# A change to a kernel

A Trainium2 kernel in raw Bass. Each change is traced through the code before it is run; then its result is given, and at the end why.

## The inputs

From the reference program:

~~~python
kernel_name = 'mk_perceiver_d2_seqx_r8_3d9806'
~~~

The reference program's inputs, by name, type and shape:

~~~text
x: float32 [32, 32, 128]
ctx_1024: float32 [32, 257, 128]
L0_attn_Wk: float32 [128, 128]
L0_attn_Wv: float32 [128, 128]
L0_attn_Wr: float32 [128, 128]
L0_attn_Wo: float32 [128, 128]
L0_attn_time_decay: float32 [128]
L0_attn_time_first: float32 [128]
L0_attn_time_mix_key: float32 [128]
L0_attn_time_mix_value: float32 [128]
L0_attn_time_mix_receptance: float32 [128]
L0_ffn_shared_up: float32 [512, 128]
L0_ffn_shared_gate: float32 [512, 128]
L0_ffn_shared_down: float32 [128, 512]
L0_ffn_routed_up: float32 [7, 512, 128]
L0_ffn_routed_gate: float32 [7, 512, 128]
L0_ffn_routed_down: float32 [7, 128, 512]
L0_ffn_router_w: float32 [7, 128]
L1_xattn_w1: float32 [128, 512]
L1_xattn_b1: float32 [512]
L1_xattn_w2: float32 [512, 128]
L1_xattn_b2: float32 [128]
L1_xattn_g1: float32 [128]
L1_xattn_beta1: float32 [128]
L1_xattn_g2: float32 [128]
L1_xattn_beta2: float32 [128]
L1_xattn_g3: float32 [128]
L1_xattn_beta3: float32 [128]
L1_attn_Wq: float32 [128, 128]
L1_attn_bq: float32 [128]
L1_attn_Wk: float32 [128, 128]
L1_attn_bk: float32 [128]
L1_attn_Wv: float32 [128, 128]
L1_attn_bv: float32 [128]
L1_attn_Wo: float32 [128, 128]
L1_attn_bo: float32 [128]
L1_attn_Whel: float32 [16, 64, 8]
L1_attn_bhel: float32 [16, 64]
L1_ffn_gate: float32 [128, 16]
L1_ffn_W1: float32 [16, 128, 256]
L1_ffn_b1: float32 [16, 256]
L1_ffn_W2: float32 [16, 256, 128]
L1_ffn_b2: float32 [16, 128]
~~~

## The kernel

This version passes the check below. Parts that the changes do not touch are left out, as marked.

~~~python
import math
from contextlib import ExitStack
import concourse.bass as bass
from concourse import mybir
F32 = mybir.dt.float32
F32R = mybir.dt.float32r
BF16 = mybir.dt.bfloat16
I32 = mybir.dt.int32
ALU = mybir.AluOpType
ACT = mybir.ActivationFunctionType
AX = mybir.AxisListType
P = 128
NSEQ, T, D = 32, 32, 128
NT = NSEQ * T // P
HT = NT // 2
HN = HT * P
SPT = P // T
SPH = SPT * HT
S = 257
EPS = 1e-5
NE0, FF0, TOP0 = 8, 512, 2
NE1, FF1, TOP1 = 16, 256, 3
FFD = 512
NH, HD, HP = 16, 8, 32
NEG = -1e38
# ... lines 26 to 37 stand in the diff
    for name, width in table:
        out[name] = (at, width)
        at += width
    return out, at
VEC_AT, VEC_W = offsets(VECS)
MAT_AT, MAT_W = offsets(MATS)
ROW_AT, ROW_W = offsets(ROWS)
CON_AT, CON_W = offsets(CONSTS)
def build(nc, d):
    with ExitStack() as ctx:
        def sb(name, shape, dt=F32):
            return ctx.enter_context(nc.sbuf_tensor(name, shape, dt))
        def sem(name):
            return ctx.enter_context(nc.semaphore(name))
        turn = [ctx.enter_context(nc.psum_tensor(f"turn{k}", [P, 512], F32)) for k in range(2)]
        pair = [ctx.enter_context(nc.psum_tensor(f"pair{k}", [P, 2, 512], F32)) for k in range(3)]
        bank = [turn[k][:, :] for k in range(2)] + [pair[k][:, j, :] for k in range(3) for j in range(2)]
        vec = sb("vec", [P, VEC_W])
        mat = sb("mat", [P, MAT_W])
        row = sb("row", [P, ROW_W])
        con = sb("con", [P, CON_W])
        selb = sb("selb", [3 * NE1, NE0 + 1 + NE1], BF16)
        mb2 = sb("mb2", [3 * NE1, D])
        identb = sb("identb", [P, P], BF16)
        zerob = sb("zerob", [P, P], BF16)
        cq, ck = sb("cq", [P, 1]), sb("ck", [P, 1])
        X = sb("X", [P, NT, D])
        Y = sb("Y", [P, NT, D])
        Y2b = sb("Y2b", [P, NT * D + 8])
        Y2 = Y2b[:, 0:NT * D].rearrange("p (t h) -> p t h", t=NT)
        YT = sb("YT", [P, NT * P])
        st = sb("st", [P, NT, 6])
        mv = sb("mv", [P, NT, 2])
# ... lines 71 to 77 stand in the diff
        arena_r = sb("arena_r", [P, NSEQ * (S + 2 * D)], F32R)
        zT = arena[:, 0:NSEQ * S].rearrange("p (b s) -> p b s", s=S)
        z = arena[:, NSEQ * S:NSEQ * (S + 2 * D)].rearrange("p (b c h) -> p b c h", c=2, h=D)
        zlast = sb("zlast", [SPT, NT, D])
        work = sb("work", [P, 18 * HN + 8])
        W0C, W1C = 3 * FF0, 2 * 2 * FF1
        yTh, yTl = sb("yTh", [P, NT * P], F32R), sb("yTl", [P, NT * P], F32R)
        gp, gq, gr = (sb(n, [P, NT, NE1]) for n in ("gp", "gq", "gr"))
        gs1 = sb("gs1", [P, NT])
        gpart = sb("gpart", [P, NT * 3 * NE1], BF16)
        g3b = sb("g3b", [3 * NE1, NT * P], BF16)
        wraw = sb("wraw", [P, W0C])
        wh = [sb(f"wh{k}", [P, W0C], F32R) for k in range(2)]
        wl = [sb(f"wl{k}", [P, W0C], F32R) for k in range(2)]
        xch = [sb(f"xch{k}", [P, HN], F32R) for k in range(2)]
        xcl = [sb(f"xcl{k}", [P, HN], F32R) for k in range(2)]
        ph = [sb(f"ph{k}", [P, HN], F32R) for k in range(2)]
        pl = [sb(f"pl{k}", [P, HN], F32R) for k in range(2)]
        def slot(k, n=1):
            return work[:, k * HN:(k + n) * HN]
        def vcol(name, k=0, n=1):
            return vec[:, VEC_AT[name][0] + k:VEC_AT[name][0] + k + n]
        def mcol(name, k=0, n=None):
            a, w = MAT_AT[name]
            return mat[:, a + k:a + k + (w if n is None else n)]
        def rcol(name):
            return row[:, ROW_AT[name][0]:ROW_AT[name][0] + D]
        def ccol(name):
            return con[:, CON_AT[name][0]:CON_AT[name][0] + CON_AT[name][1]]
        def half(buf, h):
            return buf[:, h * HT:(h + 1) * HT, :].rearrange("p t h -> p (t h)")
        def yt(h):
            return YT[:, h * HN:(h + 1) * HN]
        def blk(ap, i):
            return ap[:, i * P:(i + 1) * P]
        ident = ccol("ident")
        cprobs = lambda t: work[:, t * 260:t * 260 + S]
        clast = lambda t: work[:, 2100 + t * SPT:2100 + (t + 1) * SPT]
        cpT = lambda t: work[:, 2200 + t * 256:2200 + (t + 1) * 256]
        clastT = lambda t: work[0:SPT, 4300 + t * P:4300 + (t + 1) * P]
        rmix = lambda h, g: slot(3 * h + g)
        rexp = lambda h, k: slot(6 + 4 * h + k)
        mpo, mo, tdt = slot(14), slot(15), slot(16)
        run = [work[:, 17 * HN:18 * HN + 1], Y2b[:, 0:HN + 1], Y2b[:, HN + 2:2 * HN + 3]]
        rw = lambda h: rexp(h, 0)
        xc = slot(0)
        act_out, prod = [slot(1), slot(2)], [slot(3), slot(4), slot(9), slot(10)]
        moe_copy = lambda h: slot(5 + h)
        g3f = work[0:3 * NE1, 7 * HN:9 * HN]
        sprob, spT, smask = (lambda h: slot(11 + h)), (lambda h: slot(13 + h)), (lambda h: slot(15 + h))
        hid = lambda h: slot(4 * h, 4)
        HEL = [(u // 4, u % 4) for u in range(8)]
        aslot = lambda k: arena[:, k * HN:(k + 1) * HN]
        rot = lambda n: aslot(n % 8)
        dot_q, dot_k = (lambda u: aslot(8 + u % 2)), (lambda u, k: aslot(10 + 2 * k + u % 2))
        rslot = lambda k: arena_r[:, k * HN:(k + 1) * HN]
        qe_h, qe_l = (lambda h, w: rslot(22 + 4 * h + 2 * w)), (lambda h, w: rslot(23 + 4 * h + 2 * w))
        sq = lambda m: slot(4 + 2 * (m % 2), 2)
        n2 = lambda m: slot(8 + m % 2)
        sx, ex, ets = (lambda u: slot(10 + u % 2)), (lambda u: slot(12 + u % 2)), (lambda u: slot(14 + u % 2))
        oT = lambda h: slot(16)
        hsum, hm = (lambda u: hstat[:, 16 * (u % 2):16 * (u % 2) + 16]), hstat[:, 32:48]
        vb_at = [Y2b[:, 0:HN], Y2b[:, HN:2 * HN], arena[:, 30 * HN:31 * HN], arena[:, 31 * HN:32 * HN],
                 wraw[:, 0:HN], wraw[:, HN:2 * HN], wraw[:, 2 * HN:3 * HN], slot(17)]
        vb = lambda t: vb_at[t]
        def own_banks(rows):
            return pair[2][rows, :, :].rearrange("p j (i k t) -> p j i k t", i=2, k=2)[:, :, :, :, rows]
        def own_scores(u, p, rows):
# ... lines 146 to 152 stand in the diff
            return gpart[:, 0:NT * 3 * w].rearrange("p (t n) -> p t n", t=NT)
        x_loaded, con_loaded, par_loaded, zl_loaded = sem("x_loaded"), sem("con_loaded"), sem("par_loaded"), sem("zl_loaded")
        z_loaded = [sem(f"z_loaded{t}") for t in range(NT)]
        dve_step, act_step, pool_step = sem("dve_step"), sem("act_step"), sem("pool_step")
        const_ready = sem("const_ready")
        eps_ready, n_var, n_inv = sem("eps_ready"), sem("n_var"), sem("n_inv")
        tok_ready = sem("tok_ready")
        tr_done = sem("tr_done")
        feat_ready = sem("feat_ready")
        y_hi, y_lo = sem("y_hi"), sem("y_lo")
        c_scores, c_max, c_probs, c_last, c_ptr, c_pT, c_out, c_x = (
            sem("c_" + n) for n in ("scores", "max", "probs", "last", "ptr", "pT", "out", "x"))
        r_decay = sem("r_decay")
        r_ymix, r_mix, r_kvr, r_kv, r_er, r_max, r_arg, r_parg, r_exp, r_ev, r_rw, r_out = (
            sem("r_" + n) for n in ("ymix", "mix", "kvr", "kv", "er", "max", "arg", "parg", "exp", "ev", "rw", "out"))
        m_logits, m_shift, m_exp, m_parts, m_gT, m_g3 = (
# ... lines 169 to 175 stand in the diff
            sem("h_" + n) for n in ("s", "sxa", "sxd", "sub", "exp", "sum", "et", "ets", "pv", "o", "out", "x"))
        moe = [{n: sem(f"moe{k}_{n}") for n in (
            "wload", "whi", "wsplit", "gbc", "xcm", "xch", "xcp", "gate", "mm", "act", "mul", "hi", "prod", "down",
            "accdone", "copied", "back", "x")} for k in range(2)]
        stored = sem("stored")
        NF0, NF1 = FF0 // P, FF1 // P
        STEPS0 = [(k, h, f) for k in range(2) for h in range(2) for f in range(NF0)]
        STEPS1 = [(k, h, f) for k in range(4) for h in range(2) for f in range(NF1)]
        FREE0 = {"mul": 2, "prod": 4, "down": 2, "xcm": 2, "mm": 2 * NF0}
        FREE1 = {"mul": 2 * NF1, "prod": 4, "down": 4, "act": 4}
        WC = FF0
        WCH0, WCH1 = W0C // WC, W1C // WC
        ph4 = [b[:, 0:HN] for b in ph] + [b[:, W1C:W1C + HN] for b in wh]
        pl4 = [b[:, 0:HN] for b in pl] + [b[:, W1C:W1C + HN] for b in wl]
        def bodies(eng, n, body):
            with eng.Fori(0, n - 1) as i:
                body(i, False)
            body(n - 1, True)
        def own_wait(eng):
            eng.nop(nofuse=True)
        block = ctx.enter_context(nc.Block())
        @block.sync
        def _(sp):
            xv = d["x"].rearrange("(t p) h -> p t h", p=P)
            sp.dma_start(X[:, :, :], xv).then_inc(x_loaded, 16)
            sp.dma_start(con[:, :], d["con"]).then_inc(con_loaded, 16)
            sp.dma_start(zlast[:, :, :], d["zlast"]).then_inc(zl_loaded, 16)
            for t in range(NT):
                sp.dma_start(zT[:, SPT * t:SPT * t + SPT, :], d["zT"][t]).then_inc(z_loaded[t], 16)
                sp.dma_start(z[:, SPT * t:SPT * t + SPT, :, :], d["z"][t]).then_inc(z_loaded[t], 16)
            sp.dma_start(vec[:, :], d["vec"]).then_inc(par_loaded, 16)
            sp.dma_start(mat[:, :], d["mat"]).then_inc(par_loaded, 16)
            sp.dma_start(row[:, :], d["row"].to_broadcast([P, ROW_W])).then_inc(par_loaded, 16)
            sp.dma_start(mb2[:, :], d["mb2"]).then_inc(par_loaded, 16)
            for k, (w, cols, n) in enumerate(((d["w0"], W0C, NE0), (d["w1"], W1C, NE1 // 2))):
                m = moe[k]
                if k == 1:
                    sp.wait_ge(moe[0]["wsplit"], NE0 * WCH0)
                    sp.wait_ge(h_pv, len(HEL))
                sp.dma_start(wraw[:, 0:cols], w[0]).then_inc(m["wload"], 16)
                with sp.Fori(1, n) as e:
                    sp.wait_ge(m["wsplit"], (WCH0, WCH1)[k] * e)
                    sp.dma_start(wraw[:, 0:cols], w[bass.ds(e, 1), :, :].rearrange("e p n -> p (e n)"))\
                        .then_inc(m["wload"], 16)
            ov = d["out"].rearrange("(t p) h -> p t h", p=P)
            for h in range(2):
                sp.wait_ge(moe[1]["x"], h + 1)
                sp.dma_start(ov[:, h * HT:(h + 1) * HT, :], X[:, h * HT:(h + 1) * HT, :]).then_inc(stored, 16)
            sp.wait_ge(stored, 32)
        @block.tensor
        def _(pe):
            turns = [0]
            def turn4(src):
                n = turns[0]
                turns[0] += 1
                pe.wait_ge(tok_ready, n + 1)
                if n >= 2:
                    pe.wait_ge(feat_ready, n - 1)
                for i in range(HT):
                    last = pe.transpose(blk(bank[n % 2], i), src(i), ident)
                last.then_inc(tr_done, 1)
                return n + 1
            def mm3(out, ah, al, bh, bl, start, stop):
                pe.matmul(out, ah, bh, start=start, stop=False)
                pe.matmul(out, ah, bl, start=False, stop=False)
                return pe.matmul(out, al, bh, start=False, stop=stop)
            def cross(call):
                def scores(t):
                    u = NT * call + t
                    pe.wait_ge(z_loaded[t], 32)
                    if u >= 2:
                        pe.wait_ge(c_last, u - 1)
                    for j in range(SPT):
                        b = SPT * t + j
                        last = pe.matmul(bank[2 + u % 2][T * j:T * j + T, 0:S], YT[:, b * T:(b + 1) * T], zT[:, b, :],
                                         start=True, stop=True)
                    last.then_inc(c_scores, 1)
                def turn_probs(t):
                    u = NT * call + t
                    pe.wait_ge(c_last, u + 1)
                    if u >= 2:
                        pe.wait_ge(c_pT, u - 1)
                    b = bank[4 + u % 2]
                    for c in range(2):
                        pe.transpose(blk(b, c), blk(cprobs(t), c), ident)
                    pe.transpose(b[0:SPT, 2 * P:3 * P], clast(t), ident).then_inc(c_ptr, 1)
                def weigh(t):
                    u = NT * call + t
                    pe.wait_ge(c_pT, u + 1)
                    if u >= 2:
                        pe.wait_ge(c_x, u - 1)
                    o = bank[6 + u % 2]
                    pe.matmul(o[:, 0:D], clastT(t), zlast[:, t, :], start=True, stop=False, skip_group_check=True)
                    for j in range(SPT):
                        for c in range(2):
                            last = pe.matmul(o[T * j:T * j + T, 0:D], cpT(t)[:, c * P + T * j:c * P + T * j + T],
                                             z[:, SPT * t + j, c, :], start=False, stop=c == 1, skip_group_check=True)
                    last.then_inc(c_out, 1)
                scores(0)
                scores(1)
                for t in range(NT + 1):
                    if t < NT:
                        turn_probs(t)
                    if t + 2 < NT:
                        scores(t + 2)
                    if t >= 1:
                        weigh(t - 1)
            def route(name, ne, rows, call):
                for t in range(NT):
                    last = pe.matmul(bank[2][:, t * NE1:t * NE1 + ne], blk(YT, t), mcol(name), start=True, stop=True)
# ... lines 286 to 296 left out
            def turn_back(m):
                for h in range(2):
                    pe.wait_ge(m["copied"], h + 1)
                    for i in range(HT):
                        last = pe.transpose(blk(bank[2 + h], i), blk(moe_copy(h), i), ident)
                    last.then_inc(m["back"], 1)
            acc = [bank[6], bank[7]]
            def moe0():
# ... lines 305 to 312 left out
                def up(i, q, last=False):
# ... lines 314 to 320 left out
                    a, b = slice(f * P, (f + 1) * P), slice(FF0 + f * P, FF0 + (f + 1) * P)
# ... lines 322 to 328 left out
                def down(i, q):
                    k, h, f = STEPS0[q]
                    pe.wait_ge(m["prod"], len(STEPS0) * i + q + 1 + FREE0["prod"])
                    c = slice(2 * FF0 + f * P, 2 * FF0 + (f + 1) * P)
# ... lines 333 to 351 left out
            def moe1():
# ... lines 353 to 358 left out
                def up(i, q):
# ... lines 360 to 362 left out
                    if f == 0:
# ... lines 364 to 367 left out
                        pe.matmul(bank[h], selb[:, bass.ds(expert + (NE0 + 1), 1)].to_broadcast([3 * NE1, P]),
                                  g3b[:, cols], start=True, stop=True).then_inc(m["gbc"], 1)
                    pe.wait_ge(m["act"], base + q - 3 + FREE1["act"])
                    a = slice((k % 2) * 2 * FF1 + f * P, (k % 2) * 2 * FF1 + (f + 1) * P)
                    mm3(bank[2 + q % 4], wh[k // 2][:, a], wl[k // 2][:, a], yTh[:, cols], yTl[:, cols], True, True)\
                        .then_inc(m["mm"], 1)
                def down(i, q):
                    k, h, f = STEPS1[q]
                    pe.wait_ge(m["prod"], len(STEPS1) * i + q + 1 + FREE1["prod"])
                    c = slice((k % 2) * 2 * FF1 + FF1 + f * P, (k % 2) * 2 * FF1 + FF1 + (f + 1) * P)
# ... lines 378 to 386 left out
                bodies(pe, NE1 // 4, body)
                close(acc, 3 * NE1, m)
# ... lines 389 to 479 left out
            def rotate(u, w, j):
                h, g = HEL[u]
                n, pr = 4 * u + 2 * w + j, 2 * g + j
# ... lines 483 to 486 left out
                cols = slice((pr // 4) * 256, (pr // 4 + 1) * 256)
                for c in range(2):
                    o = bank[2 + n % 4][:, c * 256:(c + 1) * 256]
                    last = mm3(o, whel(wh, 2 * pr + c), whel(wl, 2 * pr + c), qe_h(h, w)[:, cols], qe_l(h, w)[:, cols],
# ... lines 491 to 509 left out
            def turn_weights(u):
# ... lines 511 to 516 left out
                for i in range(HT):
                    last = pe.transpose(blk(bank[0], i), blk(ex(u), i), ident)
# ... lines 519 to 531 left out
            def values(t, b):
                by_slot = mcol("WvT").rearrange("p (g s x) -> p s g x", g=4, s=4)
                for s in range(4):
                    for j in range(SPT):
                        c = (t * SPT + j) * T
                        last = pe.matmul(b[32 * s:32 * s + 32, 32 * j:32 * j + 32], YT[:, c:c + T], by_slot[:, s],
# ... lines 538 to 555 left out
            pe.wait_ge(h_w, 1)
# ... lines 557 to 599 left out
            route("gate", NE1, 3 * NE1, 1)
            moe1()
        @block.scalar
        def _(act):
# ... lines 604 to 637 left out
            act.activation(tdn[:, :], vcol("td"), ACT.Exp).then_inc(r_decay, 1)
            for h in range(2):
                copy_turned(yt(h))
                act.wait_ge(feat_ready, 2 + h + 1)
                for g, name in enumerate(("tmk", "tmv", "tmr")):
                    act.activation(rmix(h, g), yt(h), ACT.Copy, scale=vcol(name)).then_inc(r_ymix, 1)
# ... lines 644 to 683 left out
                    act.activation(ph[q % 2][:, :], prod[q % 4], ACT.Copy).then_inc(m["hi"], 1)
            m = moe[0]
            act.preload_act_table(ACT.Silu)
            for c in range(WCH0):
                weights_hi(m, 0, 0, c, None)
            act.wait_ge(m["xcm"], 1 + FREE0["xcm"])
            act.activation(xch[0][:, :], xc, ACT.Copy).then_inc(m["xch"], 1)
            bodies(act, NE0 // 2, body0)
            act.wait_ge(m["accdone"], 1)
            for h in range(2):
                act.activation(moe_copy(h), bank[6 + h], ACT.Copy).then_inc(m["copied"], 1)
            act.preload_act_table_set(LN_EXP)
            inverse_std(0, 1)
            for h in range(2):
                copy_turned(yt(h))
            for h in range(2):
                act.wait_ge(a_masked, h + 1)
                for i in range(HT):
                    t = h * HT + i
                    last = act.activation(blk(sprob(h), i), blk(smask(h), i), ACT.Exp, bias=nmx[:, t:t + 1],
                                          scale=scale, accum_out=ssum[:, t:t + 1])
                last.then_inc(a_prob, 1)
            for h in range(2):
                copy_turned(spT(h))
            inverse_std(0, 1)
            for h in range(2):
                copy_turned(yt(h))
            for t in range(NT):
                act.wait_ge(c_max, t + 1)
                act.activation(cprobs(t), bank[2 + t % 2][:, 0:S], ACT.Exp, bias=nmx[:, t:t + 1], scale=scale,
                               accum_out=ssum[:, t:t + 1]).then_inc(c_probs, 1)
            inverse_std(0, 1)
            for h in range(2):
                copy_turned(yt(h))
                for f in range(FFD // P):
                    u = h * (FFD // P) + f
                    act.wait_ge(f_h, u + 1)
                    act.activation(hid(h)[:, f * HN:(f + 1) * HN], bank[2 + u % 2], ACT.Relu,
                                   bias=vcol("db1", f)).then_inc(f_relu, 1)
            def squares(m):
                if m >= 2:
                    act.wait_ge(h_n2, m - 1)
                for j in range(2):
                    n = 2 * m + j
                    act.wait_ge(h_hel, n + 1)
                    for c in range(2):
                        at = j * HN + c * 256
                        last = act.activation(sq(m)[:, at:at + 256], bank[2 + n % 4][:, c * 256:(c + 1) * 256],
                                              ACT.Square, bias=hel_bias(n, c))
                    last.then_inc(h_sq, 1)
            def inverse(m):
                act.wait_ge(h_n2, m + 1)
                step(act.activation(n2(m), n2(m), ACT.Ln, scale=float(2 ** 20)))
                act.activation(n2(m), n2(m), ACT.Exp, scale=-0.5, bias=(cq, ck)[m % 2][:, :]).then_inc(h_inv, 1)
            def extract(u, p):
                act.wait_ge(h_s, 2 * u + p + 1)
                if u >= 2:
                    act.wait_ge(h_exp, u - 1)
                for j in (2, 3):
                    rows = slice(T * j, T * j + T)
                    last = act.activation(own_scores(u, p, rows), own_banks(rows), ACT.Copy)
                last.then_inc(h_sxa, 1)
            def prepare(h):
                copy_turned(yt(h))
                for w, name in enumerate(("bqE", "bkE")):
                    act.wait_ge(h_e, 2 * h + w + 1)
                    for g in range(2):
                        c = slice(g * 256, (g + 1) * 256)
                        last = act.activation(qe_h(h, w)[:, c], bank[6 + w][:, c], ACT.Identity, bias=vcol(name, g))
                    last.then_inc(h_eh, 1)
                round_turned(h)
            for h in range(2):
                inverse_std(h)
                inverse_std(h)
                if h == 0:
                    prepare(0)
            for u in range(len(HEL) + 2):
                if u < len(HEL):
                    act.wait_ge(h_d, 2 * u + 1)
                    if u >= 2:
                        act.wait_ge(h_s, 2 * u - 2)
                    act.activation(dot_q(u), bank[0], ACT.Identity, bias=vcol("bqD", u % 4)).then_inc(h_dq, 1)
                if u >= 2:
                    act.wait_ge(h_sub, u - 1)
                    if u >= 4:
                        act.wait_ge(h_et, u - 3)
                        act.wait_ge(h_sum, u - 3)
                    act.activation(ex(u - 2), sx(u - 2), ACT.Exp, scale=0.5 * float(HD) ** -0.5).then_inc(h_exp, 1)
                if u < len(HEL):
                    squares(2 * u)
                    squares(2 * u + 1)
                    inverse(2 * u)
                if u >= 2:
                    act.wait_ge(h_et, u - 1)
                    if u >= 4:
                        act.wait_ge(h_pv, u - 3)
                    act.activation(ets(u - 2), bank[0], ACT.Copy).then_inc(h_ets, 1)
                if u < len(HEL):
                    inverse(2 * u + 1)
                if u == 0:
                    prepare(1)
                if 1 <= u <= len(HEL):
                    extract(u - 1, 0)
                if u == 6:
                    copy_turned(oT(0))
                if 1 <= u <= len(HEL):
                    extract(u - 1, 1)
                if u == 9:
                    inverse_std(0)
                    copy_turned(yt(0))
                    round_turned(0)
            copy_turned(oT(1))
            inverse_std(1)
            copy_turned(yt(1))
            round_turned(1)
            act.wait_ge(m_shift, 2)
            act.activation(gq[:, :, 0:NE1], gq[:, :, 0:NE1], ACT.Exp).then_inc(m_exp, 1)
            m = moe[1]
            act.sem_inc(m["act"], FREE1["act"])
            def relu(i, q):
                base = len(STEPS1) * i
                m = moe[1]
                act.wait_ge(m["mm"], base + q + 1)
                act.wait_ge(m["mul"], base + q - 1 + FREE1["mul"])
                own_wait(act)
                k, h, f = STEPS1[q % len(STEPS1)]
                at = 4 * NF1 * i + (VEC_AT["b1m"][0] + q // (2 * NF1) * NF1 + f)
                act.activation(act_out[q % 2], bank[2 + q % 4], ACT.Relu, bias=vec[:, bass.ds(at, 1)])\
                    .then_inc(m["act"], 1)
            def body1(i, last):
                m, base = moe[1], len(STEPS1) * i
                for q in range(len(STEPS1)):
                    act.wait_ge(m["mul"], base + q + 1 + FREE1["mul"])
                    act.wait_ge(m["down"], base + q - 3 + FREE1["down"])
                    act.activation(ph4[q % 4], prod[q % 4], ACT.Copy).then_inc(m["hi"], 1)
                    if not last or q + 2 < len(STEPS1):
                        relu(i, q + 2)
            relu(0, 0)
            relu(0, 1)
            bodies(act, NE1 // 4, body1)
            act.wait_ge(m["accdone"], 1)
# ... lines 825 to 827 left out
        def _(pool):
# ... lines 829 to 833 left out
            pool.tensor_copy(identb[:, :], ident)
            pool.tensor_copy(selb[:, :], con[0:3 * NE1, CON_AT["sel0"][0]:CON_AT["sel1"][0] + CON_AT["sel1"][1]])\
# ... lines 836 to 868 left out
            parts = [(wh[0][:, :], wl[0][:, :], mcol("Whel", 0, W0C)),
                     (wh[1][:, 0:HN], wl[1][:, 0:HN], mcol("Whel", W0C, HN)),
# ... lines 871 to 876 left out
            last.then_inc(h_w, 1)
# ... lines 878 to 912 left out
            bodies(pool, NE1 // 4, pool_body1)
        @block.vector
        def _(dve):
# ... lines 916 to 952 left out
            def cross(call):
# ... lines 954 to 969 left out
                for t in range(NT + 2):
                    if t < NT:
                        u = NT * call + t
                        dve.wait_ge(c_probs, u + 1)
                        dve.tensor_scalar(clast(t), ccol("seq4"), cprobs(t)[:, S - 1:S], None, ALU.mult)\
# ... lines 975 to 979 left out
                        dve.tensor_copy(clastT(t), b[0:SPT, 2 * P:3 * P])
# ... lines 981 to 988 left out
            def softmax_router(ne, r0, call):
                dve.wait_ge(m_logits, call + 1)
                lg = bank[2][:, 0:NT * NE1].rearrange("p (t e) -> p t e", e=NE1)[:, :, 0:ne]
# ... lines 992 to 1035 left out
            for g, name in enumerate(("tmk", "tmv", "tmr")):
                dve.tensor_scalar(omt[:, g:g + 1], vcol(name), -1.0, 1.0, ALU.mult, ALU.add)
# ... lines 1038 to 1041 left out
            newseq = ccol("newseq").rearrange("p (a t) -> p a t", a=1).to_broadcast([P, SPH, T])
            step(dve.tensor_scalar(tdt.rearrange("p (b t) -> p b t", t=T), newseq, tdn[:, :], None, ALU.add))
            for h in range(2):
                dve.wait_ge(feat_ready, 2 + h + 1)
                yv = yt(h).rearrange("p (b t) -> p b t", t=T)
                for g, name in enumerate(("tmk", "tmv", "tmr")):
                    mix = rmix(h, g).rearrange("p (b t) -> p b t", t=T)
                    dve.wait_ge(r_ymix, 3 * h + g + 1)
                    dve.scalar_tensor_tensor(mix[:, :, 1:T], yv[:, :, 0:T - 1], omt[:, g:g + 1], mix[:, :, 1:T],
                                             ALU.mult, ALU.add).then_inc(r_mix, 1)
            for h in range(2):
# ... lines 1053 to 1063 left out
                b3 = lambda a: a.rearrange("p (b t) -> p b t", t=T)
                step(dve.tensor_tensor(b3(mpo), b3(mxp), newseq, ALU.add))
                step(dve.scalar_tensor_tensor(mo, K, vcol("tf"), mpo, ALU.add, ALU.max))
                dve.tensor_tensor(E1, mpo, mo, ALU.subtract).then_inc(r_arg, 1)
                dve.scalar_tensor_tensor(E2, K, vcol("tf"), mo, ALU.add, ALU.subtract).then_inc(r_arg, 1)
# ... lines 1069 to 1137 left out
            for h in range(2):
                hs = slice(h * HT, (h + 1) * HT)
                s3 = smask(h).rearrange("p (t k) -> p t k", t=HT)
                causal = ccol("causal").rearrange("p (a k) -> p a k", a=1).to_broadcast([P, HT, P])
                dve.wait_ge(a_scores, h + 1)
                step(dve.tensor_tensor(s3, bank[2 + h].rearrange("p (t k) -> p t k", t=HT), causal, ALU.add))
# ... lines 1144 to 1173 left out
            def split_qk(h):
                for w, name in enumerate(("bqE", "bkE")):
                    dve.wait_ge(h_eh, 2 * h + w + 1)
                    for g in range(2):
                        c = slice(g * 256, (g + 1) * 256)
                        last = dve.scalar_tensor_tensor(qe_l(h, w)[:, c], bank[6 + w][:, c], vcol(name, g),
                                                        qe_h(h, w)[:, c].bitcast(F32), ALU.add, ALU.subtract)
                    last.then_inc(h_ec, 1)
            finish_decoder(0)
            split_qk(0)
            finish_decoder(1)
            def mask_dot(u):
                dve.wait_ge(h_d, 2 * u + 2)
                if u >= 2:
                    dve.wait_ge(h_s, 2 * u - 2)
                bias = vcol("bkD", u % 4)
                dve.tensor_scalar(dot_k(u, 0), bank[1], bias, ccol("maskA"), ALU.add, ALU.mult)
                dve.tensor_scalar(dot_k(u, 1), bank[1], bias, ccol("maskB"), ALU.add, ALU.mult).then_inc(h_dk, 1)
            def extract(u, p):
                dve.wait_ge(h_s, 2 * u + p + 1)
                if u >= 2:
                    dve.wait_ge(h_exp, u - 1)
                for j in (0, 1):
                    rows = slice(T * j, T * j + T)
                    last = dve.tensor_copy(own_scores(u, p, rows), own_banks(rows))
                last.then_inc(h_sxd, 1)
            def normalise(m):
                dve.wait_ge(h_inv, m + 1)
                if m >= 4:
                    dve.wait_ge(h_s, 2 * (m // 2) - 2)
                for j in range(2):
                    n = 2 * m + j
                    inv = n2(m)[:, j * 256:(j + 1) * 256].rearrange("p (b s) -> p b s", s=T // 2)
                    for c in range(2):
                        out = rot(n).rearrange("p (b c s) -> p c b s", c=2, s=T // 2)[:, c]
                        src = bank[2 + n % 4][:, c * 256:(c + 1) * 256].rearrange("p (b s) -> p b s", s=T // 2)
                        last = dve.scalar_tensor_tensor(out, src, hel_bias(n, c), inv, ALU.add, ALU.mult)
                    last.then_inc(h_norm, 1)
            def value_blocks(t, b):
                dve.wait_ge(h_v, t + 1)
                keep = ccol("slot4").rearrange("p (a s x) -> p a s x", a=1, s=4).to_broadcast([P, 4, 4, HD])
                for j in range(SPT):
                    v = b[:, 32 * j:32 * j + 32].rearrange("p (g a x) -> p g a x", g=4, a=1).to_broadcast([P, 4, 4, HD])
                    last = dve.tensor_tensor(vb(t).rearrange("p (g b s x) -> p b g s x", g=4, b=4, s=4)[:, j], v, keep,
                                             ALU.mult)
                last.then_inc(h_vb, 1)
            def softmax_shift(u):
                dve.wait_ge(h_sxd, 2 * u + 2)
                dve.wait_ge(h_sxa, 2 * u + 2)
                s3 = sx(u).rearrange("p (g t) -> p g t", t=T)
                step(dve.tensor_reduce(hm, s3, AX.X, ALU.max))
                top = hm.rearrange("p (g a) -> p g a", a=1).to_broadcast([P, NH, T])
                dve.tensor_tensor(s3, s3, top, ALU.subtract).then_inc(h_sub, 1)
            def softmax_sum(u):
                dve.wait_ge(h_exp, u + 1)
                r = hsum(u)
                step(dve.tensor_reduce(r, ex(u).rearrange("p (g t) -> p g t", t=T), AX.X, ALU.add))
                dve.reciprocal(r, r).then_inc(h_sum, 1)
            def result(u):
                h, g = HEL[u]
                dve.wait_ge(h_pv, u + 1)
                dve.wait_ge(h_sum, u + 1)
                for j in range(SPT):
                    rows = slice(T * j, T * j + T)
                    inv = hsum(u)[rows, :].rearrange("p (i s a) -> p i s a", i=4, a=1).to_broadcast([T, HT, 4, HD])
                    src = bank[1][rows, :].rearrange("p (i b s x) -> p b i s x", i=4, b=4, s=4)[:, j]
                    out = Y[rows, h * HT:(h + 1) * HT, g * 32:(g + 1) * 32].rearrange("p i (s x) -> p i s x", s=4)
                    last = dve.tensor_tensor(out, src, inv, ALU.mult)
                last.then_inc(h_o, 1)
                if g == 3:
                    dve.wait_ge(h_o, u + 1)
                    v = Y[:, h * HT:(h + 1) * HT, :]
                    dve.tensor_tensor(v, v, along("bv"), ALU.add).then_inc(tok_ready, 1)
                    xv = X[:, h * HT:(h + 1) * HT, :]
                    step(dve.tensor_tensor(xv, xv, along("bo"), ALU.add))
            def add_out(h):
                dve.wait_ge(h_out, h + 1)
                dve.tensor_tensor(half(X, h), bank[1], half(X, h), ALU.add).then_inc(h_x, 1)
            for u in range(len(HEL) + 2):
                if u == 0:
                    for t in range(HT):
                        value_blocks(t, bank[6 + t % 2])
                if u < len(HEL):
                    mask_dot(u)
                if u >= 2:
                    softmax_sum(u - 2)
                if u < len(HEL):
                    normalise(2 * u)
                if 1 <= u <= len(HEL):
                    extract(u - 1, 0)
                if u < len(HEL):
                    normalise(2 * u + 1)
                if u == 0:
                    split_qk(1)
                if 1 <= u <= HT:
                    value_blocks(HT + u - 1, bank[0])
                if u >= 2:
                    result(u - 2)
                if 1 <= u <= len(HEL):
                    extract(u - 1, 1)
                if u == 6:
                    add_out(0)
                if 1 <= u <= len(HEL):
                    softmax_shift(u - 1)
                if u == 8:
                    layernorm((0,), X, Y)
            add_out(1)
            dve.wait_ge(h_x, 2)
            layernorm((1,), X, Y)
            softmax_router(NE1, 0, 1)
            keep_top(TOP1, NE1, 0, "rev1")
            step(dve.tensor_scalar(gs1[:, :], gs1[:, :], 1e-12, None, ALU.max))
            step(dve.reciprocal(gs1[:, :], gs1[:, :]))
            step(dve.tensor_tensor(gp[:, :, :], gp[:, :, :], over_experts(gs1, NE1), ALU.mult))
            routing_parts(NE1, 1)
            m = moe[1]
            dve.sem_inc(m["mul"], FREE1["mul"])
            dve.sem_inc(m["prod"], FREE1["prod"])
            def weigh(i, q):
                base = len(STEPS1) * i
                k, h, f = STEPS1[q % len(STEPS1)]
                dve.wait_ge(m["act"], base + q + 1 + FREE1["act"])
                if f == 0:
                    dve.wait_ge(m["gbc"], 8 * i + q // NF1 + 1)
                dve.wait_ge(m["prod"], base + q - 3 + FREE1["prod"])
                dve.tensor_tensor(prod[q % 4], act_out[q % 2], bank[h], ALU.mult).then_inc(m["mul"], 1)
            def body1(i, last):
                for q in range(len(STEPS1)):
                    if not last or q + 1 < len(STEPS1):
                        weigh(i, q + 1)
                    dve.wait_ge(m["hi"], len(STEPS1) * i + q + 1)
                    dve.tensor_tensor(pl4[q % 4], prod[q % 4], ph4[q % 4].bitcast(F32), ALU.subtract)\
                        .then_inc(m["prod"], 1)
            weigh(0, 0)
            bodies(dve, NE1 // 4, body1)
            moe_end(m)
def kernel(**inputs):
    import numpy as np
    import concourse.bacc as bacc
    from concourse.bass_utils import run_bass_kernel_spmd
    a = {k: np.asarray(v) for k, v in inputs.items()}
    f32 = np.float32
    def columns(v, n):
        return v.reshape(n, P).T
    def chunks(m):
        return m.reshape(-1, P, m.shape[1]).transpose(1, 0, 2).reshape(P, -1)
    slots = [4 * g + 2 * k + j for g in range(4) for j in range(2) for k in range(2)]
    slot_feats = np.array([s * HD + e for s in slots for e in range(HD)])
    strip_of = {0: 0, 2: 1, 1: 2, 3: 3}
    def strips(m):
        out = np.zeros((m.shape[1], 4, 4, T), f32)
        for g in range(4):
            for r, s in strip_of.items():
                out[:, g, s, 0:HD] = m[(4 * g + r) * HD:(4 * g + r + 1) * HD].T
        return out.reshape(m.shape[1], 4 * P)
    wh_ = a["L1_attn_Whel"].reshape(NH, HP, 2, HD)
    whel = np.zeros((2, 8, HD, NH // 2, 2, 2, 2, HP), f32)
    bhel = np.zeros((2, 2, HP, NH // 2, 2), f32)
    for u in range(NH // 2):
        for j in range(2):
            hd = 2 * u + j
            for par in range(2):
                for c in range(2):
                    whel[par, hd % 8, :, u, c, j, par, :] = wh_[hd, :, c, :].T
# ... lines 1338 to 1343 stand in the diff
            "tmr": a["L0_attn_time_mix_receptance"][:, None], "td": a["L0_attn_time_decay"][:, None],
# ... lines 1345 to 1351 stand in the diff
            "WoT": a["L1_attn_Wo"].T[slot_feats], "Whel": whel, "WqD": strips(a["L1_attn_Wq"]),
            "WkD": strips(a["L1_attn_Wk"]), "gate": a["L1_ffn_gate"]}
    rows = {"g1": a["L1_xattn_g1"], "be1": a["L1_xattn_beta1"], "g2": a["L1_xattn_g2"], "be2": a["L1_xattn_beta2"],
            "g3": a["L1_xattn_g3"], "be3": a["L1_xattn_beta3"], "b2": a["L1_xattn_b2"],
            "bv": a["L1_attn_bv"][slot_feats], "bo": a["L1_attn_bo"]}
    tok = np.arange(P)
    same = tok[:, None] // T == tok[None, :] // T
    sel = np.zeros((P, NE0 + 1 + NE1), f32)
    for part in range(3):
        for e in range(NE0):
            sel[part * NE0 + e, e] = 1
        for e in range(NE1):
            sel[part * NE1 + e, NE0 + 1 + e] = 1
# ... lines 1365 to 1370 stand in the diff
              "sel0": sel[:, 0:NE0 + 1], "sel1": sel[:, NE0 + 1:]}
    def pack(table, parts):
        for name, width in table:
            assert parts[name].shape[1] == width, (name, parts[name].shape)
        return np.concatenate([np.asarray(parts[name], f32) for name, _ in table], 1)
    ctx_ = a["ctx_1024"].reshape(NT, SPT, S, D)
    gate = np.concatenate([a["L0_ffn_shared_gate"][None], a["L0_ffn_routed_gate"]])
    up = np.concatenate([a["L0_ffn_shared_up"][None], a["L0_ffn_routed_up"]])
    down = np.concatenate([a["L0_ffn_shared_down"][None], a["L0_ffn_routed_down"]])
    down = down.transpose(0, 2, 1).reshape(NE0, FF0 // P, P, D).transpose(0, 2, 1, 3).reshape(NE0, P, FF0)
    w2 = a["L1_ffn_W2"].reshape(NE1, FF1 // P, P, D).transpose(0, 2, 1, 3).reshape(NE1, P, FF1)
    w1 = np.concatenate([a["L1_ffn_W1"], w2], 2)
    arrays = {
        "x": a["x"].reshape(NT * P, D),
# ... lines 1385 to 1391 stand in the diff
    }
    arrays = {k: np.ascontiguousarray(v) for k, v in arrays.items()}
    nc = bacc.Bacc("TRN2", target_bir_lowering=False, num_devices=1)
    args = {k: nc.dram_tensor(f"in_{k}", v.shape, F32, kind="ExternalInput").ap() for k, v in arrays.items()}
    args["out"] = nc.dram_tensor("out_x", (NT * P, D), F32, kind="ExternalOutput").ap()
    build(nc, args)
    r = run_bass_kernel_spmd(nc, [{f"in_{k}": v for k, v in arrays.items()}], core_ids=[0])
    return r.results[0]["out_x"].reshape(NSEQ, T, D)
~~~

## The check

Each version is built for the chip and then run in the instruction-level simulator with its race detector on. The run must end, and the outputs must be finite and agree with the reference within bounds. A version can fail by a data race, a semaphore race, a deadlock, NaN or inf, wrong values, a read of memory that it has not written, or a refusal by the build. The simulator fills memory that was never written with NaN and refuses most reads of bytes that still belong to an earlier tile.

## Change 1, to the kernel above

~~~diff
--- before.py
+++ after.py
@@ -26,12 +26,12 @@
 LN2 = math.log(2.0)
 QF = float(HD) ** 0.5 / HP
 VECS = [("tmk", 1), ("tmv", 1), ("tmr", 1), ("td", 1), ("tf", 1), ("db1", FFD // P), ("bqE", 2), ("bkE", 2), ("bqD", 4), ("bkD", 4),
-        ("b1m", NE1 * FF1 // P), ("bhel", NH // 2 * 2)]
+        ("b1m", NE1 * FF1 // P)]
 MATS = [("Wk", D), ("Wv", D), ("Wr", D), ("Wo", D), ("router", NE0 - 1), ("dw1", FFD), ("dw2", FFD),
         ("WqE", D), ("WkE", D), ("WvT", D), ("WoT", D), ("Whel", NH // 2 * 2 * P), ("WqD", 4 * P), ("WkD", 4 * P),
         ("gate", NE1)]
 ROWS = [("g1", D), ("be1", D), ("g2", D), ("be2", D), ("g3", D), ("be3", D), ("b2", D), ("bv", D), ("bo", D)]
-CONSTS = [("ident", P), ("causal", P), ("seq4", SPT), ("slot4", SPT * HD), ("maskA", 1), ("maskB", 1),
+CONSTS = [("ident", P), ("causal", P), ("seq4", SPT), ("slot4", SPT * HD), ("biaslo", 1), ("maskA", 1), ("maskB", 1),
           ("newseq", T), ("rev0", NE0 - 1), ("rev1", NE1), ("sel0", NE0 + 1), ("sel1", NE1)]
 def offsets(table):
     at, out = 0, {}
@@ -71,7 +71,7 @@
         ve, ry, rt = sb("ve", [P, NT]), sb("ry", [P, NT]), sb("rt", [P, NT])
         nmx, ssum = sb("nmx", [P, NT]), sb("ssum", [P, NT])
         omt, tdn = sb("omt", [P, 3]), sb("tdn", [P, 1])
-        hstat = sb("hstat", [P, 48])
+        hstat, bhel = sb("hstat", [P, 48]), sb("bhel", [P, NH])
         eps = sb("eps", [P, 1])
         with nc.sbuf_tensor("arena", [P, NSEQ * (S + 2 * D)], F32) as arena:
             pass
@@ -146,7 +146,7 @@
             return sx(u)[rows, :].rearrange("p (i j k t) -> p j i k t", i=4, j=2, k=2)[:, :, 2 * p:2 * p + 2]
         def hel_bias(n, c):
             pr = 2 * HEL[n // 4][1] + n % 2
-            return vcol("bhel", 2 * pr + c)
+            return bhel[:, 2 * pr + c:2 * pr + c + 1]
         def whel(parts, k):
             return parts[k // 12][:, (k % 12) * P:(k % 12 + 1) * P]
         def parts_of(w):
@@ -169,7 +169,7 @@
             sem("m_" + n) for n in ("logits", "shift", "exp", "parts", "gT", "g3"))
         a_scores, a_masked, a_prob, a_out, a_y2 = (sem("a_" + n) for n in ("scores", "masked", "prob", "out", "y2"))
         f_h, f_relu, f_out, f_sum = (sem("f_" + n) for n in ("h", "relu", "out", "sum"))
-        h_w = sem("h_w")
+        h_w, bias_loaded = sem("h_w"), sem("bias_loaded")
         h_e, h_eh, h_ec, h_hel, h_sq, h_sum2, h_n2, h_inv, h_norm, h_d, h_dq, h_dk, h_v, h_vb = (
             sem("h_" + n) for n in ("e", "eh", "ec", "hel", "sq", "sum2", "n2", "inv", "norm", "d", "dq", "dk", "v", "vb"))
         h_s, h_sxa, h_sxd, h_sub, h_exp, h_sum, h_et, h_ets, h_pv, h_o, h_out, h_x = (
@@ -1338,6 +1338,9 @@
                     bhel[j, par, :, u, c] = a["L1_attn_bhel"][hd].reshape(HP, 2)[:, c]
     whel = whel.reshape(P, -1)
     bhel = bhel.reshape(P, -1)
+    hbias = np.zeros((34, 3 * FF0), f32)
+    hbias[0:2] = bhel.T.reshape(-1)[0:3 * FF0]
+    hbias[32:34, 0:16 * P - 3 * FF0] = bhel.T.reshape(-1)[3 * FF0:]
     def parity_bias(b):
         return np.concatenate([b.reshape(2, 64).T] * 2, 0)
     vecs = {"tmk": a["L0_attn_time_mix_key"][:, None], "tmv": a["L0_attn_time_mix_value"][:, None],
@@ -1345,7 +1348,7 @@
             "tf": a["L0_attn_time_first"][:, None], "db1": columns(a["L1_xattn_b1"], FFD // P),
             "bqE": parity_bias(a["L1_attn_bq"]), "bkE": parity_bias(a["L1_attn_bk"]),
             "bqD": strips(a["L1_attn_bq"][:, None]).reshape(4, P).T, "bkD": strips(a["L1_attn_bk"][:, None]).reshape(4, P).T,
-            "b1m": columns(a["L1_ffn_b1"].reshape(-1), NE1 * FF1 // P), "bhel": bhel}
+            "b1m": columns(a["L1_ffn_b1"].reshape(-1), NE1 * FF1 // P)}
     mats = {"Wk": a["L0_attn_Wk"], "Wv": a["L0_attn_Wv"], "Wr": a["L0_attn_Wr"], "Wo": a["L0_attn_Wo"],
             "router": a["L0_ffn_router_w"].T, "dw1": a["L1_xattn_w1"], "dw2": chunks(a["L1_xattn_w2"]),
             "WqE": a["L1_attn_Wq"].T, "WkE": a["L1_attn_Wk"].T, "WvT": a["L1_attn_Wv"][slot_feats].T,
@@ -1365,6 +1368,7 @@
     consts = {"ident": np.eye(P), "causal": np.where(same & (tok[None, :] <= tok[:, None]), 0, NEG),
               "seq4": tok[:, None] // T == np.arange(SPT), "slot4": tok[:, None] // T == np.arange(SPT * HD) // HD,
               "maskA": (tok // T % 2 == 0)[:, None], "maskB": (tok // T % 2 == 1)[:, None],
+              "biaslo": -(tok % 2).astype(f32)[:, None],
               "newseq": np.broadcast_to(np.where(np.arange(T) == 0, NEG, 0), (P, T)),
               "rev0": np.broadcast_to(np.arange(NE0 - 1, 0, -1), (P, NE0 - 1)),
               "rev1": np.broadcast_to(np.arange(NE1, 0, -1), (P, NE1)),
@@ -1385,7 +1389,7 @@
         "zT": ctx_.transpose(0, 3, 1, 2), "z": ctx_[:, :, 0:2 * P].reshape(NT, SPT, 2, P, D).transpose(0, 3, 1, 2, 4),
         "zlast": ctx_[:, :, S - 1].transpose(1, 0, 2),
         "vec": pack(VECS, vecs), "mat": pack(MATS, mats), "row": pack(ROWS, {k: v[None] for k, v in rows.items()}),
-        "con": pack(CONSTS, consts),
+        "con": pack(CONSTS, consts), "hbias": hbias,
         "mb2": np.concatenate([a["L1_ffn_b2"]] * 3),
         "w0": np.concatenate([gate.transpose(0, 2, 1), up.transpose(0, 2, 1), down], 2),
         "w1": w1.reshape(NE1 // 2, 2, P, 2 * FF1).transpose(0, 2, 1, 3).reshape(NE1 // 2, P, 4 * FF1),
~~~

### Trace

1. The hunks in order.
   - Tables: `VECS` loses `("bhel", NH // 2 * 2)`. `CONSTS` gains `("biaslo", 1)` between `slot4` and `maskA`.
   - Buffers: `bhel = sb("bhel", [P, NH])` is a new F32 SBUF tensor of 16 columns, declared beside `hstat`.
   - `hel_bias(n, c)` now returns `bhel[:, 2 * pr + c:2 * pr + c + 1]` in place of a column of `vec`.
   - Semaphores: `bias_loaded` is created beside `h_w`.
   - Host: a `hbias` array of shape (34, 1536) is filled from the host array `bhel`. `bhel` leaves `vecs`, `biaslo` enters `consts`, and `hbias` enters `arrays`.
   - No hunk touches an engine block: not sync, tensor, scalar, pool or vector.

2. Table widths.
   - `vec` before was 5 + 4 + 2 + 2 + 4 + 4 + 32 + 16 = 69 columns, and it is now 53. `bhel` was the last entry, so no other vector offset moves.
   - `con` grows from 374 to 375. `maskA`, `maskB`, `newseq`, `rev0`, `rev1`, `sel0` and `sel1` move by one column, and each printed user goes through `ccol` or `CON_AT`.
   - The pool copy into `selb` reads from `CON_AT["sel0"][0]` to the end of `sel1`: 9 + 16 = 25 columns, still adjacent and equal to `selb`'s NE0 + 1 + NE1 = 25.
   - `pack` asserts the widths. `biaslo` is `-(tok % 2)[:, None]`, width 1. `vecs` has no leftover key that the table needs. All hold.

3. Host shapes.
   - The host `bhel` has 2·2·32·8·2 = 2048 values, reshaped to (128, 16). `bhel.T.reshape(-1)` has 2048.
   - `hbias[0:2] = ...[0:1536]` broadcasts one row into two.
   - `hbias[32:34, 0:512] = ...[1536:]` takes 2048 − 1536 = 512 values, which match. No host error.

4. Space, in bytes per partition.
   - `vec` 212, `mat` 5143·4 = 20572, `row` 4608, `con` 1500: 26892.
   - `selb` 50, `mb2` 512, `identb` and `zerob` 512, `cq`/`ck` 8: 27974.
   - `X`, `Y`, `YT` 12288 and `Y2b` 4128: 44390.
   - `st` 192, `mv` 64, `ve`/`ry`/`rt` 96, `nmx`/`ssum` 64, `omt`/`tdn` 16, `hstat` 192, `bhel` 64, `eps` 4: 45082.
   - `arena_r` 32·513·4 = 65664: 110746. `zlast` 4096 and `work` 36896: 151738.
   - `yTh`/`yTl` 8192, the gate buffers 1536 + 32 + 768 + 2048: 164314.
   - `wraw` 6144, `wh`/`wl` 24576, `xch`/`xcl`/`ph`/`pl` 16384: 211418.
   - The Trainium skill's SBUF page gives about 208 KiB usable, about 212,800 bytes. That leaves about 1,400 bytes, and the change itself adds −64 + 4 + 64 = 4 bytes. The declarations fit, with any padding nearly unchanged too.

5. Who writes the new SBUF tensor `bhel`? The sync block loads `X`, `con`, `zlast`, the `zT` and `z` slices, `vec`, `mat`, `row`, `mb2`, then `wraw`. None of these names `bhel` or `d["hbias"]`. The previous bias values arrived inside `sp.dma_start(vec[:, :], d["vec"]).then_inc(par_loaded, 16)`, and that transfer now carries 53 columns without them.

6. Could a left-out line write it? Those lines are the same before and after the change. Before it, `build` had no tensor `bhel`, no `bias_loaded` and no `d["hbias"]`, so an unchanged line that named one of them would have raised an error in the passing version. The host array `bhel` belongs to `kernel`, a different function. A write by an out-of-range view of a neighbour is not shown in any printed line. `Whel` is split by the pool into `wh`/`wl`, and that does not produce a bias either.

7. Could the bias have been folded into the rotation matmul, making the reads dead? The names `biaslo` and the rows 0:2 and 32:34 of `hbias` suggest that intent, but no changed line adds such a matmul. The readers remain:
   - `squares(m)`: `act.activation(sq(m)..., bank[2 + n % 4]..., ACT.Square, bias=hel_bias(n, c))`.
   - `normalise(m)`: `dve.scalar_tensor_tensor(out, src, hel_bias(n, c), inv, ALU.add, ALU.mult)`.

8. First trips. For u = 0 the scalar engine calls `squares(0)`: m = 0, j = 0, n = 0, `HEL[0]` = (0, 0), pr = 0, c = 0, so the bias is `bhel[:, 0:1]`. It waits `h_hel` ≥ 1, a count on the PE's rotation, which has nothing to do with loading a bias. The 128 values of that column have no writer, so this is a read of unwritten bytes. c = 1 reads column 1. In the middle, n = 14 gives `HEL[3]` = (0, 3), pr = 6, columns 12 and 13. Last, n = 31 gives `HEL[7]` = (1, 3), pr = 7, columns 14 and 15. The indices stay inside 16 columns; all of them are unwritten.

9. What follows numerically: an ACTIVATE computes `func(scale * in + bias)` by the ScalarE page of the Trainium skill, so a NaN bias makes `sq(0)` NaN; the rotated values, to which `normalise` adds the same bias, would carry NaN to the scores and `X`. This is later than the read itself.

10. Synchronisation. `bias_loaded` is never incremented and never waited on in printed lines, so it neither hangs nor races. With one more semaphore the printed list stays below the 256 on the core, of which some are reserved. Is a DRAM input without a reader a fault? `in_hbias` is merely declared and bound; nothing printed depends on it. No added access exists that another engine could race with.

11. Operand form: `bhel[:, k:k+1]` is a [128, 1] F32 per-partition operand, the same form as the `vec` column, legal for both engines. The build therefore has no printed reason to refuse it.

12. Weighing: the fault is certain on every schedule, since no writer of `bhel` exists. It is met first at the scalar engine's `squares(0)` as a read of never-written SBUF; NaN in the outputs would be its consequence. The forecast is failure by an uninitialised read, with NaN as the nearest alternative label.

Verdict before the run: it reads memory that it has not written, or goes out of bounds (chance of passing: 2 in 100).

### Result

The version read memory that it had not written, or went out of bounds.

~~~text
RuntimeError: Attempt to read data for sbuf tensor bhel (id: 30) accessed memory that's uninitialized
~~~

## Trying a fix

Steps 5 and 8 found it: `bhel` (id 30) has no load, and `squares(0)` is the first printed read. The repair must supply a transfer and waits on `bias_loaded`; `hbias` must arrive as [128, 16], because its 34-row form has no printed on-chip turn.

~~~diff
--- before.py
+++ after.py
@@ -208,4 +208,5 @@
             sp.dma_start(row[:, :], d["row"].to_broadcast([P, ROW_W])).then_inc(par_loaded, 16)
             sp.dma_start(mb2[:, :], d["mb2"]).then_inc(par_loaded, 16)
+            sp.dma_start(bhel[:, :], d["hbias"]).then_inc(bias_loaded, 16)
             for k, (w, cols, n) in enumerate(((d["w0"], W0C, NE0), (d["w1"], W1C, NE1 // 2))):
                 m = moe[k]
@@ -722,4 +723,6 @@
                                    bias=vcol("db1", f)).then_inc(f_relu, 1)
             def squares(m):
+                if m == 0:
+                    act.wait_ge(bias_loaded, 16)
                 if m >= 2:
                     act.wait_ge(h_n2, m - 1)
@@ -1199,4 +1202,6 @@
                 last.then_inc(h_sxd, 1)
             def normalise(m):
+                if m == 0:
+                    dve.wait_ge(bias_loaded, 16)
                 dve.wait_ge(h_inv, m + 1)
                 if m >= 4:
@@ -1339,7 +1344,5 @@
     whel = whel.reshape(P, -1)
     bhel = bhel.reshape(P, -1)
-    hbias = np.zeros((34, 3 * FF0), f32)
-    hbias[0:2] = bhel.T.reshape(-1)[0:3 * FF0]
-    hbias[32:34, 0:16 * P - 3 * FF0] = bhel.T.reshape(-1)[3 * FF0:]
+    hbias = bhel
     def parity_bias(b):
         return np.concatenate([b.reshape(2, 64).T] * 2, 0)
~~~

One transfer writes all 2048 values of `bhel`, and both printed readers wait for its full count of 16 before their first use. The separate semaphore leaves the counts on `par_loaded` alone, and no SBUF space is added. The column order is the one that `vec` carried, so the values should agree. What remains is a left-out reader of `hel_bias` on a third engine, or a second fault hidden behind the read; neither looks likely. Chance of passing: 92 in 100.

The patched version passed the check.

The run confirms that one load plus the waits cures the fault; the patched version was not run on a chip, and no hunk was tested alone. The wait in `normalise` is more than needed: `h_inv` already follows the scalar engine's wait. The patch gives up the 34-row form of `hbias` and leaves `biaslo` without a printed use. "`hbias` must arrive as [128, 16]" is too strong: rows 0 and 32 hold all 2048 values, which strided transfers could read. "Must supply a transfer and waits on `bias_loaded`" is too strong as well: another semaphore could count the transfer, and the scalar engine's wait alone orders both printed readers.

## Why change 1 failed

A per-partition bias operand such as `bhel` needs a writer before its read, by the stated check and the message. Before the change the `vec` transfer, counted on `par_loaded`, was that writer. The DMA page of the Trainium skill adds that only the full increment, here 16, shows that the data has landed. By the code a chip would be harmed too: the bias would be whatever bytes that SBUF held (not run).

The trace in hindsight. The forecast was right, by the right cause. Step 5 decided it, and step 6 ruled out left-out lines that name the new tensor: such an unchanged line would have broken the passing version. Recounted values agree: 53 columns in `vec`, 375 in `con`, 211418 bytes, and columns 12 and 13 for n = 14. The failing run settles that the build accepts the kernel and that the unwritten read stops the run; the pass of the patched version agrees with the missing load as the cause. Which instruction read first, given in step 8, stays likely rather than shown.

To carry over. When a change moves an operand out of a packed, loaded table into a tensor of its own, look for an instruction that writes the new tensor, by a load or on the chip, and for an order after that write in each engine that reads it, for example by a wait or a chain of waits; a host array and a declared semaphore provide neither.
